# A change to a kernel

A Trainium2 kernel in raw Bass. Each change is traced through the code before it is run; then its result is given, and at the end why.

## The inputs

From the reference program:

~~~python
kernel_name = 'mk_cond_seq_d2_seqx_r8_99d3f7'
~~~

The reference program's inputs, by name, type and shape:

~~~text
x: float32 [8, 256, 128]
itok_B_34_63: int32 [8]
fside_Bx16xSxS_0: float32 [8, 16, 256, 256]
itok_B_0_15: int32 [8]
mask_Bx1xSxS_bk0: bool [8, 1, 256, 256]
L0_cond_W_ada: float32 [128, 256]
L0_cond_b_ada: float32 [256]
L0_cond_Wq: float32 [128, 128]
L0_cond_bq: float32 [128]
L0_cond_Wk: float32 [128, 128]
L0_cond_bk: float32 [128]
L0_cond_Wv: float32 [128, 128]
L0_cond_bv: float32 [128]
L0_cond_Wo: float32 [128, 128]
L0_cond_bo: float32 [128]
L0_cond_W1: float32 [128, 512]
L0_cond_b1: float32 [512]
L0_cond_W2: float32 [512, 128]
L0_cond_b2: float32 [128]
L0_cond_g2: float32 [128]
L0_cond_beta2: float32 [128]
L1_cond_down_W: float32 [32, 128]
L1_cond_down_b: float32 [32]
L1_cond_up_W: float32 [128, 32]
L1_cond_up_b: float32 [128]
L1_cond_expert_W: float32 [16, 32, 32]
L1_cond_expert_b: float32 [16, 32]
L1_cond_domain_emb: float32 [16, 32]
L1_cond_ln_gamma: float32 [128]
L1_cond_ln_beta: float32 [128]
~~~

## The kernel

This version passes the check below. Parts that the changes do not touch are left out, as marked.

~~~python
import concourse.bass as bass
from concourse import mybir
from contextlib import ExitStack
def cond_seq_kernel(nc, x, tstep, fside, domain, mask, wts, cols, rows, down, up, expert,
                    identf, identb, out):
    fp32 = mybir.dt.float32
    bf16 = mybir.dt.bfloat16
    i32 = mybir.dt.int32
    u8 = mybir.dt.uint8
    ALU = mybir.AluOpType
    ACT = mybir.ActivationFunctionType
    B, S, D = x.shape
    H = fside.shape[1]
    HD = D // H
    P = 128
    QT = S // P
    FF = 4
    A = down.shape[1]
    NE = 16
    G = 4
    NG = H // G
    QS = float(HD) ** -0.5
    EPS = 1e-5
    MASKED = -3.0e38
    RING = 8
    NPT = 8
    NPARTS = 3
    KROWS = NPARTS * NPARTS * HD
    LAG = 4
    VHEADS = [h for h in range(0, H, 2) if h != 12]
    MHEADS = (3, 5, 7, 9, 11, 13, 15)
# ... lines 32 to 34 left out
    RESCALE, STEPS_T = 4000.0, 100.0
    ROUND = 12582912.0
    ROUNDS = 3
    MAGIC = float(0x5F3759DF)
    parts_dram = nc.dram_tensor("parts_dram", [2, 2, NPARTS, HD, H, S], bf16).ap()
    ctx = ExitStack()
    with ctx:
        def sb(name, shape, dt=fp32):
            return ctx.enter_context(nc.sbuf_tensor(name, shape, dt))
        def sem(name):
            return ctx.enter_context(nc.semaphore(name))
        wts_sb = sb("wts_sb", [P, wts.shape[1]])
        WQ, WK, WV, WO = (wts_sb[:, i * D:(i + 1) * D] for i in range(4))
        WADA = wts_sb[:, 4 * D:6 * D]
# ... lines 49 to 53 left out
        def col(i, n=1, p=P):
            return cols_sb[0:p, i:i + n]
# ... lines 56 to 75 left out
        F = sb("F", [P, RING, G, QT, S])
        mx = sb("mx", [P, 2, QT, H])
        nanfix = sb("nanfix", [P, 2, QT, H])
        PT = sb("PT", [P, NPT, QT, S])
# ... lines 80 to 93 left out
        ghid = hid
        expert_sb = PT[0:A + 1, :, :, :].rearrange("p n t s -> p (n t s)")[:, 0:expert.shape[1]]
        eoT = PT[0:A + 1, 0:4, :, :].rearrange("p n t s -> p (n t) s")
        emb = sb("emb", [P, 8, B])
# ... lines 98 to 109 left out
        banks = [ctx.enter_context(nc.psum_tensor(f"bank{i}", [P, 512], fp32)) for i in range(8)]
        SB = banks[0:2]
        ZB = banks[2:4]
        CB = banks[4]
        MA, MB, MC = banks[5:8]
        GROUPS = [(i, i + 1) for i in range(0, B - 2, 2)] + [(B - 2,), (B - 1,)]
        SHARED = 2
        EB = ZB[0]
        UB = [ZB[1], SB[0], SB[1], CB, MB]
        def turned_ctx_banks(c):
            return SB if c == B - 1 else (MB, MC)
        names = """w_in w2_in w2_halved cols_in rows_in down_in up_in expert_in idf_in idb_in
# ... lines 122 to 125 left out
            nan_ready turned probs_ready ctx_done ctxA_ready tc_done rsum_fixed rsum_inv
            ctxn_ready tc2_done ctxT_ready o_done x2_ready stats2 y2_seed nt2_step z2_ready
            t2_done hT_ready ff1_done u_ready th_ready g_ready ff2_done x3_ready dn_done hid_ready
            ghid_ready eo_done eo_ready up_done st3_step y3_seed nt3_step y_step y_ready
            nmr_ready y_norm last_step last_ready
            out_done""".split()
        sm = {n: sem(n) for n in names}
# ... lines 133 to 139 left out
        STEPS = range(-1, B + 1)
        def item(n, back):
            return n - back if 0 <= n - back < B else None
        def turning(n, h):
            s = H * n + h - LAG
            return (s // H, s % H) if 0 <= s < B * H else None
        def using(n, h):
            if n == B:
                return {3: (B - 1, NG - 2), 5: (B - 1, NG - 1)}.get(h)
            s = H * n + h - LAG - (G - 1) - 2
            return (s // H, s % H // G) if 0 <= s < B * H and s % G == 0 else None
        def newton_seed(dve, mv, nt, stats_sem, seed_sem, v0, s0, n):
            dve.wait_ge(stats_sem, v0)
            nc.vector.tensor_scalar(nt[:, 2, :], mv, EPS, None, ALU.add).then_inc(seed_sem, 1)
            dve.wait_ge(seed_sem, s0 + 1)
            nc.vector.tensor_scalar(nt[:, 0, :], nt[:, 2, :], -0.5, None, ALU.mult).then_inc(seed_sem, 1)
            nc.vector.tensor_scalar(nt[:, 3, :].bitcast(i32), nt[:, 2, :].bitcast(i32), 1, None,
                                    ALU.logical_shift_right).then_inc(seed_sem, 1)
            dve.wait_ge(seed_sem, s0 + 3)
            nc.vector.tensor_scalar(nt[:, 1, :].bitcast(i32), nt[:, 3, :].bitcast(i32), -1.0, MAGIC,
                                    ALU.mult, ALU.add).then_inc(seed_sem, 1)
        def newton_round(dve, nt, step_sem, k):
            if k:
                dve.wait_ge(step_sem, 3 * k)
            nc.vector.tensor_tensor(out=nt[:, 2, :], in0=nt[:, 1, :], in1=nt[:, 1, :],
                                    op=ALU.mult).then_inc(step_sem, 1)
            dve.wait_ge(step_sem, 3 * k + 1)
            nc.vector.tensor_tensor(out=nt[:, 3, :], in0=nt[:, 2, :], in1=nt[:, 0, :],
                                    op=ALU.mult).then_inc(step_sem, 1)
            dve.wait_ge(step_sem, 3 * k + 2)
            nc.vector.scalar_tensor_tensor(nt[:, 1, :], nt[:, 3, :], 1.5, nt[:, 1, :],
                                           ALU.add, ALU.mult).then_inc(step_sem, 1)
        def newton_steps(dve, nt, seed_sem, s0, step_sem, k0):
            dve.wait_ge(seed_sem, s0)
            for r in range(ROUNDS):
                newton_round(dve, nt, step_sem, k0 + r)
        NSTEP = 3 * ROUNDS
        NSEED = 4
        @block.sync
        def _(sp):
            def load_x(b):
                sp.dma_start(x_sb[:, b, :, :], x[b].rearrange("(t p) d -> p t d", p=P)).then_inc(x_in[b], 16)
            def load_mask(b):
                if b >= 2:
                    sp.wait_ge(sm["maskb_ready"], b - 1)
                sp.dma_start(mask_sb[:, b % 2, :, :],
                             mask[b, 0].rearrange("(t p) k -> p t k", p=P)).then_inc(mask_in[b % 2], 16)
            def load_bias(b, g):
                r = (b * NG + g) % RING
                if b >= 2:
                    sp.wait_ge(sm["turned"], H * (b - 2) + G * (g + 1))
                sp.dma_start(F[:, r, :, :, :],
                             fside[b, G * g:G * (g + 1)].rearrange("h (t p) k -> p h t k", p=P)
                             ).then_inc(f_in[r], 16)
            sp.dma_start(emb_i[:, :], tstep.rearrange("(o b) -> o b", o=1).to_broadcast([P, B])
                         ).then_inc(sm["t_in"], 16)
            sp.dma_start(cols_sb[:, :], cols).then_inc(sm["cols_in"], 16)
            load_x(0)
            sp.dma_start(wts_sb[:, :6 * D], wts[:, :6 * D]).then_inc(sm["w_in"], 16)
            sp.dma_start(idf[:, :], identf).then_inc(sm["idf_in"], 16)
            load_mask(0)
            sp.dma_start(idb[:, :], identb).then_inc(sm["idb_in"], 16)
            load_bias(0, 0)
            for b in range(1, B):
                load_x(b)
            sp.dma_start(rows_sb[:, :, :], rows.rearrange("(o r) d -> o r d", o=1).to_broadcast([P, 3, D])
                         ).then_inc(sm["rows_in"], 16)
            sp.dma_start(dom_i[:, :], domain.rearrange("(o b) -> o b", o=1).to_broadcast([A + 1, B])
                         ).then_inc(sm["dom_in"], 16)
            sp.dma_start(expert_sb, expert).then_inc(sm["expert_in"], 16)
            for b in range(B):
                if b >= 1:
                    load_mask(b)
                    load_bias(b, 0)
                else:
                    sp.wait_ge(sm["stack_pads_set"], 1)
                for w in range(2):
                    sp.wait_ge(sm["parts_ready"], 2 * b + w + 1)
                    sp.dma_start(parts_dram[b % 2, w].rearrange("i d h s -> (d h) i s"),
                                 parts[:, w, :, :]).then_inc(parts_out[w], 16)
                if b >= 2:
                    sp.wait_ge(sm["scores_done"], H * (b - 1))
                pq = parts_dram[b % 2, 0].rearrange("i d h s -> (i d) (h s)")
                pk = parts_dram[b % 2, 1].rearrange("j d h s -> j d (h s)")
                sp.wait_ge(parts_out[0], 16 * (b + 1))
                sp.dma_start(qstack[0:KROWS, b % 2, :, :].rearrange("p h s -> p (h s)"),
                             pq.unsqueeze(0).to_broadcast([NPARTS, NPARTS * HD, H * S])
                             ).then_inc(q_in[b % 2], 16)
                sp.wait_ge(parts_out[1], 16 * (b + 1))
                for j in range(NPARTS):
                    sp.dma_start(kstack[j * NPARTS * HD:(j + 1) * NPARTS * HD, b % 2, :, :]
                                 .rearrange("p h s -> p (h s)"),
                                 pk[j].unsqueeze(0).to_broadcast([NPARTS, HD, H * S])
                                 ).then_inc(k_in[b % 2], 16)
                for g in range(1, NG):
                    load_bias(b, g)
                if b == 0:
                    sp.dma_start(wts_sb[:, 6 * D:], wts[:, 6 * D:]).then_inc(sm["w2_in"], 16)
                    sp.dma_start(down_sb[:, :], down).then_inc(sm["down_in"], 16)
                    sp.dma_start(up_sb[:, :], up).then_inc(sm["up_in"], 16)
            for q in (2, 3, 0, 1, 4):
                b0, nb = GROUPS[q][0], len(GROUPS[q])
                if q < SHARED:
                    sp.wait_ge(sm["y_ready"], q + 1)
                else:
                    sp.wait_ge(sm["last_ready"], QT * (b0 + nb - 2 * SHARED))
                sp.dma_start(out[b0:b0 + nb].rearrange("b (t p) d -> p (b t) d", p=P),
                             y[:, b0:b0 + nb, :, :].rearrange("p b t d -> p (b t) d")
                             ).then_inc(sm["out_done"], 16)
            sp.wait_ge(sm["out_done"], 16 * len(GROUPS))
        @block.gpsimd
        def _(pool):
            for st in (qstack, kstack):
                last = pool.memset(st[64:P, :, :, :].rearrange("p n h s -> p (n h s)").bitcast(i32), 0)
            last.then_inc(sm["stack_pads_set"], 1)
            pool.wait_ge(sm["stack_pads_set"], 1)
            pool.memset(vaug[:, :, :, :, :], 0.0).then_inc(sm["ones_set"], 1)
            pool.wait_ge(sm["ones_set"], 1)
            pool.memset(vaug[:, :, :, :, HD:HD + 1], 1.0).then_inc(sm["ones_set"], 1)
            def center(n, h):
                r = (n * NG + h // G) % RING
                pool.wait_ge(sm["scores_read"], H * n + h + 1)
                z = F[:, r, h % G, :, :]
                pool.tensor_tensor(out=z, in0=z, in1=mx[:, n % 2, :, h:h + 1].to_broadcast([P, QT, S]),
                                   op=ALU.subtract).then_inc(sm["pool_centered"], 1)
            def mask_scores(n, h):
                r = (n * NG + h // G) % RING
                pool.wait_ge(f_in[r], 16 * ((n * NG + h // G) // RING + 1))
                pool.wait_ge(sm["maskb_ready"], n + 1)
                z = F[:, r, h % G, :, :]
                pool.tensor_tensor(out=z, in0=z, in1=maskb[:, n % 2, :, :], op=ALU.add
                                   ).then_inc(sm["pool_masked"], 1)
            def nan_fix(n):
                if n >= 2:
                    pool.wait_ge(sm["rsum_fixed"], n - 1)
                pool.tensor_scalar(nanfix[:, n % 2, :, :], mx[:, n % 2, :, :], 2.0, 0.0,
                                   ALU.mult, ALU.mult).then_inc(sm["nan_ready"], 1)
            def qk_rest_out(b):
                pool.wait_ge(sm["qk_ready"], 4 * (b + 1))
                if b >= 1:
                    pool.wait_ge(sm["part2_ready"], b + 1)
                pool.tensor_tensor(out=qk_rest[:, :, :], in0=qkf[:, :, :], in1=parts[:, :, 0, :],
                                   op=ALU.subtract).then_inc(sm["rest_ready"], 1)
            def qk_part3(b, w):
                pool.wait_ge(sm["part2_ready"], b + 2)
                pool.tensor_tensor(out=parts[:, w, 2, :], in0=qk_rest[:, w, :], in1=parts[:, w, 1, :],
                                   op=ALU.subtract).then_inc(sm["parts_ready"], 1)
            def eo_ones(n):
                pool.wait_ge(sm["ctx_done"], NG * B)
                pool.wait_ge(sm["nan_ready"], B)
                pool.memset(eoT[A:A + 1, :, :], 1.0).then_inc(sm["pads_set"], 1)
                pool.wait_ge(sm["pads_set"], 1)
            def gamma_beta(j):
                yt = y[:, 2 * j:2 * j + 2, :, :].rearrange("p b t d -> p (b t) d")
                pool.wait_ge(sm["y_norm"], 2 * QT * (j + 1))
                pool.tensor_tensor(out=yt, in0=yt, in1=rows_sb[:, 1:2, :].to_broadcast([P, 2 * QT, D]),
                                   op=ALU.mult).then_inc(sm["y_step"], 1)
                pool.wait_ge(sm["y_step"], j + 1)
                pool.tensor_tensor(out=yt, in0=yt, in1=rows_sb[:, 2:3, :].to_broadcast([P, 2 * QT, D]),
                                   op=ALU.add).then_inc(sm["y_ready"], 1)
# ... lines 300 to 311 left out
            eo_ones(B)
            for j in range(SHARED):
                gamma_beta(j)
        @block.scalar
        def _(act):
# ... lines 317 to 322 left out
            def x1T_out(b):
                act.wait_ge(sm["t1_done"], b + 1)
                act.wait_ge(sm["ada_ready"], 2)
                if b >= 2:
                    act.wait_ge(sm["vp_done"], b - 1)
                nc.scalar.activation(x1T[:, b % 2, :], MA[:, 0:S], ACT.Identity, bias=ada[:, 1, b:b + 1],
                                     scale=ada[:, 0, b:b + 1]).then_inc(sm["x1T_ready"], 1)
            def residual_out(b):
                act.wait_ge(sm["x1T_ready"], b + 1)
                if b >= 3:
                    act.wait_ge(sm["o_done"], b - 2)
                nc.scalar.activation(x1bT[:, b % 3, :], x1T[:, b % 2, :], ACT.Identity, bias=col(BO)
                                     ).then_inc(sm["x1bT_ready"], 1)
            def mask_bias(b):
                act.wait_ge(mask_in[b % 2], 16 * (b // 2 + 1))
                if b >= 2:
                    act.wait_ge(sm["scores_done"], H * (b - 1))
                    act.wait_ge(sm["pool_masked"], len(MHEADS) * (b - 1))
                nc.scalar.activation(maskb[:, b % 2, :, :], mask_sb[:, b % 2, :, :], ACT.Copy,
                                     scale=MASKED).then_inc(sm["maskb_ready"], 1)
            def qk_out(b):
                act.wait_ge(sm["qkp_done"], b + 1)
                if b >= 1:
                    act.wait_ge(sm["rest_ready"], b + 1)
                    for w in range(2):
                        act.wait_ge(parts_out[w], 16 * b)
                for w, bias, scale in ((0, qbias[:, :], QS), (1, col(BK), 1.0)):
                    for dst in (qkf[:, w, :], parts[:, w, 0, :]):
                        nc.scalar.activation(dst, MA[:, w * S:(w + 1) * S], ACT.Identity, bias=bias, scale=scale
                                             ).then_inc(sm["qk_ready"], 1)
            def probs(c, h):
                k = H * c + h
                act.wait_ge(sm["turned"], k + 1)
                if k == 0:
                    act.wait_ge(sm["wsel_mm"], 1)
                if k >= NPT:
                    act.wait_ge(sm["ctx_done"], (k - NPT) // G + 1)
                nc.scalar.activation(PT[:, k % NPT, :, :], ZB[k % 2][:, :].rearrange("p (t q) -> p t q", t=QT),
                                     ACT.Exp).then_inc(sm["probs_ready"], 1)
            def ctxA_out(c, j):
                act.wait_ge(sm["ctx_done"], NG * c + 2 * (j + 1))
                if c >= 1:
                    act.wait_ge(sm["tc_done"], 2 * c)
                nc.scalar.activation(ctxA[:, 2 * j:2 * j + 2, :],
                                     CB[:, :].rearrange("p (g q) -> p g q", g=2), ACT.Copy
                                     ).then_inc(sm["ctxA_ready"], 1)
            def ctxT_out(c):
                act.wait_ge(sm["tc2_done"], c + 1)
                if c >= 1:
                    act.wait_ge(sm["o_done"], c)
                nc.scalar.activation(ctxT[:, :], MB[:, 0:S], ACT.Copy).then_inc(sm["ctxT_ready"], 1)
            def x2_out(c):
                act.wait_ge(sm["o_done"], c + 1)
                if c >= 2:
                    act.wait_ge(sm["ff2_done"], c - 1)
                nc.scalar.activation(x2[:, c % 2, :, :], MC[:, 0:S].rearrange("p (t d) -> p t d", t=QT),
                                     ACT.Copy).then_inc(sm["x2_ready"], 1)
            def hT_out(c):
                act.wait_ge(sm["t2_done"], c + 1)
                if c >= 1:
                    act.wait_ge(sm["ff1_done"], 2 * c)
                nc.scalar.activation(hT[:, :], MB[:, S:2 * S], ACT.Identity, bias=col(BETA2), scale=col(G2)
                                     ).then_inc(sm["hT_ready"], 1)
            def th_out(c, j):
                act.wait_ge(sm["u_ready"], 2 * c + j + 1)
                if c >= 1:
                    act.wait_ge(sm["g_ready"], 2 * (c - 1) + j + 1)
                nc.scalar.activation(th[:, 2 * j:2 * j + 2, :], u[:, 2 * j:2 * j + 2, :], ACT.Tanh,
                                     scale=0.851).then_inc(sm["th_ready"], 1)
            def x3_out(c):
                act.wait_ge(sm["ff2_done"], c + 1)
                nc.scalar.activation(x3T[:, c, :], MA[:, 0:S], ACT.Identity, bias=col(B2)
                                     ).then_inc(sm["x3_ready"], 1)
            def hid_out(c):
                act.wait_ge(sm["dn_done"], c + 1)
                nc.scalar.activation(hid[:, c, :], MA[0:A, S:2 * S], ACT.Identity, bias=col(DOWNB, 1, A)
                                     ).then_inc(sm["hid_ready"], 1)
            def gelu(j):
                for b in GROUPS[j]:
                    act.wait_ge(sm["hid_ready"], b + 1)
                    nc.scalar.activation(ghid[:, b, :], hid[:, b, :], ACT.Gelu).then_inc(sm["ghid_ready"], 1)
            def eo_out(j):
                act.wait_ge(sm["eo_done"], j + 1)
                act.wait_ge(sm["ctx_done"], NG * B)
                for b in GROUPS[j]:
                    nc.scalar.activation(eoT[0:A, b, :], EB[0:A, (b % 2) * S:(b % 2 + 1) * S], ACT.Identity,
                                         bias=bsel[:, b:b + 1]).then_inc(sm["eo_ready"], 1)
            def norm3_out(j):
                act.wait_ge(sm["nmr_ready"], 1)
                for i in range(2 * QT * j, 2 * QT * (j + 1)):
                    t = i % (2 * QT)
                    nc.scalar.activation(y[:, i // QT, i % QT, :], UB[j][:, t * D:(t + 1) * D], ACT.Identity,
                                         bias=nmr3[:, i:i + 1], scale=nt3[:, 1, i:i + 1]
                                         ).then_inc(sm["y_norm"], 1)
            table = {0: [(x1T_out, -1)], 2: [(hT_out, 2), (qk_out, -1)],
                     6: [(lambda c: th_out(c, 0), 2)], 7: [(lambda c: th_out(c, 1), 2)],
                     5: [(residual_out, -1)], 9: [(mask_bias, -1)], 10: [(x3_out, 2), (ctxT_out, 1)],
                     12: [(x2_out, 1)], 13: [(hid_out, 2)]}
            y2, z = B - 2, B - 1
            drain = {(B, 3): [(hT_out, y2)],
                     (B, 5): [(gelu, 0), (th_out, y2, 0), (ctxT_out, z), (th_out, y2, 1), (eo_out, 0),
                              (x2_out, z), (gelu, 1), (eo_out, 1), (gelu, 2), (x3_out, y2), (hT_out, z), (hid_out, y2),
                              (gelu, 3), (eo_out, 2), (th_out, z, 0), (eo_out, 3), (th_out, z, 1),
                              (x3_out, z), (hid_out, z), (gelu, 4), (norm3_out, 0), (eo_out, 4), (norm3_out, 1)]}
            for n in STEPS:
                for h in range(H):
                    t = turning(n, h)
                    if t is not None:
                        probs(*t)
                    w = using(n, h)
                    if w is not None and w[1] % 2 == 1:
                        ctxA_out(w[0], w[1] // 2)
                    for f, back in table.get(h, []) if n < B else []:
                        c = item(n, back)
                        if c is not None:
                            f(c)
                    for f, *args in drain.get((n, h), []):
                        f(*args)
        @block.vector
        def _(dve):
            def stats1(t0, t1):
                for t in range(t0, t1):
                    if t % QT == 0:
                        dve.wait_ge(x_in[t // QT], 16)
                    nc.vector.bn_stats(st1[:, t, :], x_sb[:, t // QT, t % QT, :]).then_inc(sm["stats1"], 1)
                for t in range(t0, t1):
                    dve.wait_ge(sm["stats1"], t0 + t + 1)
                    nc.vector.bn_aggr(mv1[:, t, :], st1[:, t, :]).then_inc(sm["stats1"], 1)
            dve.wait_ge(sm["t_in"], 16)
            dve.wait_ge(sm["cols_in"], 16)
            nc.vector.tensor_copy(emb[:, 0, :], emb_i[:, :]).then_inc(sm["emb_x"], 1)
            dve.wait_ge(sm["emb_x"], 1)
            nc.vector.tensor_scalar(emb[:, 1, :], emb[:, 0, :], RESCALE / STEPS_T, None, ALU.mult
                                    ).then_inc(sm["emb_x"], 1)
            dve.wait_ge(sm["emb_x"], 2)
            nc.vector.tensor_scalar(emb[:, 0, :], emb[:, 1, :], col(FREQ), None, ALU.mult
                                    ).then_inc(sm["emb_x"], 1)
            dve.wait_ge(sm["emb_x"], 3)
            chain = [0]
            def link(ins, s="emb_silu"):
                chain[0] += 1
                ins.then_inc(sm[s], 1)
                dve.wait_ge(sm[s], chain[0])
            link(nc.vector.tensor_scalar(emb[:, 1, :], emb[:, 0, :], 1.0 / 6.283185307179586, col(PHASE),
                                         ALU.mult, ALU.add))
            link(nc.vector.tensor_scalar(emb[:, 2, :], emb[:, 1, :], ROUND, ROUND, ALU.add, ALU.subtract))
            for tau in (TAU1, TAU2, TAU3):
                link(nc.vector.scalar_tensor_tensor(emb[:, 0, :], emb[:, 2, :], -tau, emb[:, 0, :],
                                                    ALU.mult, ALU.add))
            nc.vector.tensor_scalar(emb[:, 1, :], col(PHASE).to_broadcast([P, B]), 6.283185307179586, None,
                                    ALU.mult).then_inc(sm["emb_x"], 1)
            dve.wait_ge(sm["emb_x"], 4)
            nc.vector.tensor_tensor(out=emb[:, 5, :], in0=emb[:, 0, :], in1=emb[:, 1, :], op=ALU.add
# ... lines 476 to 479 left out
            def norm1(b):
                if b >= 2:
                    dve.wait_ge(sm["t1_done"], b - 1)
                dve.wait_ge(sm["nt1_step"], NSTEP * (1 if b == 0 else 2))
                for t in range(QT):
                    k = b * QT + t
                    last = nc.vector.tensor_scalar(z1[:, b % 2, t, :], x_sb[:, b, t, :], mv1[:, k, 0:1],
                                                   nt1[:, 1, k:k + 1], ALU.subtract, ALU.mult)
                last.then_inc(sm["z1_ready"], 1)
# ... lines 489 to 517 left out
            def dlink(ins):
                dchain[0] += 1
                ins.then_inc(sm["dom_ready"], 1)
                dve.wait_ge(sm["dom_ready"], dchain[0])
# ... lines 522 to 553 left out
            def center(n, h):
                r = (n * NG + h // G) % RING
                dve.wait_ge(sm["scores_read"], H * n + h + 1)
                for t in range(QT):
                    z = F[:, r, h % G, t, :]
                    last = nc.vector.tensor_scalar(z, z, mx[:, n % 2, t, h:h + 1], None, ALU.subtract)
                last.then_inc(sm["vec_centered"], 1)
            def v_out(b):
                dve.wait_ge(sm["vp_done"], b + 1)
                dve.wait_ge(sm["rows_in"], 16)
                dve.wait_ge(sm["ones_set"], 2)
                if b >= 2:
                    dve.wait_ge(sm["ctx_done"], NG * (b - 1))
                for t in range(QT):
                    last = nc.vector.tensor_tensor(
                        out=vaug[:, b % 2, t, :, 0:HD],
                        in0=MA[:, t * D:(t + 1) * D].rearrange("p (h d) -> p h d", h=H),
                        in1=rows_sb[:, 0, :].rearrange("p (h d) -> p h d", h=H), op=ALU.add)
                last.then_inc(sm["v_ready"], 1)
            def norm_ctx(c):
                dve.wait_ge(sm["tc_done"], 2 * (c + 1))
                dve.wait_ge(sm["nan_ready"], c + 1)
# ... lines 576 to 589 left out
                last.then_inc(sm["ctxn_ready"], 1)
            def stats2(c):
                dve.wait_ge(sm["x2_ready"], c + 1)
                if c >= 1:
                    dve.wait_ge(sm["z2_ready"], c)
                for t in range(QT):
                    nc.vector.bn_stats(st2[:, t, :], x2[:, c % 2, t, :]).then_inc(sm["stats2"], 1)
                for t in range(QT):
                    dve.wait_ge(sm["stats2"], 2 * QT * c + QT + t)
                    nc.vector.bn_aggr(mv2[:, c % 2, t, :], st2[:, t, :]).then_inc(sm["stats2"], 1)
                newton_seed(dve, mv2[:, c % 2, :, 1], nt2, sm["stats2"], sm["y2_seed"], 2 * QT * (c + 1),
                            NSEED * c, QT)
            def round2(c, r):
                if r == 0:
                    dve.wait_ge(sm["y2_seed"], NSEED * (c + 1))
                newton_round(dve, nt2, sm["nt2_step"], ROUNDS * c + r)
            def norm2(c):
                dve.wait_ge(sm["nt2_step"], NSTEP * (c + 1))
                if c >= 1:
                    dve.wait_ge(sm["t2_done"], c)
                for t in range(QT):
                    last = nc.vector.tensor_scalar(z2[:, t, :], x2[:, c % 2, t, :], mv2[:, c % 2, t, 0:1],
                                                   nt2[:, 1, t:t + 1], ALU.subtract, ALU.mult)
                last.then_inc(sm["z2_ready"], 1)
            def u_out(c, j):
                dve.wait_ge(sm["ff1_done"], 2 * c + j + 1)
                if c >= 1:
                    dve.wait_ge(sm["ff2_done"], c)
                nc.vector.tensor_tensor(out=u[:, 2 * j:2 * j + 2, :],
                                        in0=(MB, MC)[j][:, :].rearrange("p (f s) -> p f s", f=2),
                                        in1=col(B1 + 2 * j, 2).unsqueeze(2).to_broadcast([P, 2, S]),
                                        op=ALU.add).then_inc(sm["u_ready"], 1)
            def halve_w2(n):
                dve.wait_ge(sm["w2_in"], 16)
                nc.vector.tensor_scalar(W2, W2, 0.5, None, ALU.mult).then_inc(sm["w2_halved"], 1)
            def g_out(c, j):
                dve.wait_ge(sm["th_ready"], 2 * c + j + 1)
                uu = u[:, 2 * j:2 * j + 2, :]
                nc.vector.scalar_tensor_tensor(uu, th[:, 2 * j:2 * j + 2, :], 1.0, uu, ALU.add, ALU.mult
                                               ).then_inc(sm["g_ready"], 1)
            def qk_part2(b):
                dve.wait_ge(sm["rest_ready"], b + 2)
                nc.vector.tensor_copy(parts[:, :, 1, :], qk_rest[:, :, :]).then_inc(sm["part2_ready"], 1)
            def group_tiles(q):
                k0 = QT * GROUPS[q][0]
                return range(k0, k0 + QT * len(GROUPS[q]))
            def up_tile(q, i):
                return UB[q][:, (i % (2 * QT)) * D:(i % (2 * QT) + 1) * D]
            def norm3_stats(q):
                dve.wait_ge(sm["up_done"], q + 1)
                tiles = group_tiles(q)
                for i in tiles:
                    nc.vector.bn_stats(st3[:, i, :], up_tile(q, i)).then_inc(sm["st3_step"], 1)
                for i in tiles:
                    dve.wait_ge(sm["st3_step"], tiles.start + i + 1)
                    nc.vector.bn_aggr(mv3[:, i, :], st3[:, i, :]).then_inc(sm["st3_step"], 1)
            RUNS = [(0, QT * (B - 1)), (QT * (B - 1), QT * B)]
            def norm3_seed(r):
                t0, t1 = RUNS[r]
                newton_seed(dve, mv3[:, t0:t1, 1], nt3[:, :, t0:t1], sm["st3_step"], sm["y3_seed"], 2 * t1,
                            NSEED * r, t1 - t0)
            def norm3_rounds(r):
                t0, t1 = RUNS[r]
                newton_steps(dve, nt3[:, :, t0:t1], sm["y3_seed"], NSEED * (r + 1), sm["nt3_step"], ROUNDS * r)
            def norm3_offset(m):
                dve.wait_ge(sm["nt3_step"], NSTEP)
                nc.vector.scalar_tensor_tensor(nmr3[:, 0:m], mv3[:, 0:m, 0], -1.0, nt3[:, 1, 0:m],
                                               ALU.mult, ALU.mult).then_inc(sm["nmr_ready"], 1)
            def norm3_gamma(q):
                for i in group_tiles(q):
                    nc.vector.scalar_tensor_tensor(y[:, i // QT, i % QT, :], up_tile(q, i), mv3[:, i, 0:1],
                                                   rows_sb[:, 1, :], ALU.subtract, ALU.mult
                                                   ).then_inc(sm["last_step"], 1)
            def norm3_beta(q, r):
                dve.wait_ge(sm["nt3_step"], NSTEP * (r + 1))
                for i in group_tiles(q):
                    dve.wait_ge(sm["last_step"], i - 2 * QT * SHARED + 1)
                    yt = y[:, i // QT, i % QT, :]
                    nc.vector.scalar_tensor_tensor(yt, yt, nt3[:, 1, i:i + 1], rows_sb[:, 2, :],
                                                   ALU.mult, ALU.add).then_inc(sm["last_ready"], 1)
            table = {0: [(lambda c: round2(c, 2), 2), (norm2, 2)], 4: [(lambda c: u_out(c, 0), 2)],
                     5: [(qk_part2, -1)], 6: [(lambda c: u_out(c, 1), 2), (v_out, 0)],
                     7: [(lambda c: g_out(c, 0), 2)], 8: [(lambda c: g_out(c, 1), 2)],
                     9: [(norm_ctx, 1)], 12: [(norm1, -2)], 13: [(stats2, 1)],
                     14: [(lambda c: round2(c, 0), 1)], 15: [(lambda c: round2(c, 1), 1)]}
            y2, z = B - 2, B - 1
            drain = {(0, 15): [(halve_w2, 0)],
                     (B, 0): [(round2, y2, 2), (norm2, y2), (u_out, y2, 0), (norm_ctx, z), (u_out, y2, 1), (g_out, y2, 0),
                              (g_out, y2, 1), (stats2, z), (round2, z, 0), (round2, z, 1), (round2, z, 2),
                              (norm2, z), (norm3_stats, 0), (norm3_stats, 1), (u_out, z, 0), (u_out, z, 1),
                              (g_out, z, 0), (g_out, z, 1), (norm3_stats, 2), (norm3_stats, 3), (norm3_seed, 0),
                              (norm3_rounds, 0), (norm3_offset, 2 * QT * SHARED), (norm3_gamma, 2),
                              (norm3_gamma, 3), (norm3_beta, 2, 0), (norm3_beta, 3, 0),
                              (norm3_stats, 4), (norm3_seed, 1), (norm3_gamma, 4), (norm3_rounds, 1),
                              (norm3_beta, 4, 1)]}
            for n in STEPS:
                for h in range(H):
                    c = item(n, 0)
                    if c is not None:
                        scores(c, h)
                        if h - 1 in VHEADS:
                            center(c, h - 1)
                    for f, back in table.get(h, []) if n < B else []:
                        c = item(n, back)
                        if c is not None and not (f is qk_part2 and c == 0):
                            f(c)
                    for f, *args in drain.get((n, h), []):
                        f(*args)
        @block.tensor
        def _(pe):
            mm = nc.tensor.matmul
            def turn(dst, src, start=True, stop=True):
                return mm(dst, src, idf[:, :], start=start, stop=stop, is_transpose=True)
            def turn_z1(b):
                pe.wait_ge(sm["z1_ready"], b + 1)
                if b == 0:
                    pe.wait_ge(sm["idf_in"], 16)
                if b >= 2:
                    pe.wait_ge(sm["v_ready"], b - 1)
                if b >= 4:
                    pe.wait_ge(sm["hid_ready"], b - 3)
                for t in range(QT):
                    last = turn(MA[:, t * P:(t + 1) * P], z1[:, b % 2, t, :])
                last.then_inc(sm["t1_done"], 1)
            def project_qk(b):
                pe.wait_ge(sm["x1T_ready"], b + 1)
                mm(MA[:, 0:S], WQ, x1T[:, b % 2, :], start=True, stop=True)
                mm(MA[:, S:2 * S], WK, x1T[:, b % 2, :], start=True, stop=True).then_inc(sm["qkp_done"], 1)
            def project_v(b):
                pe.wait_ge(sm["qk_ready"], 4 * min(b + 2, B))
                for t in range(QT):
                    last = mm(MA[:, t * D:(t + 1) * D], x1T[:, b % 2, t * P:(t + 1) * P], WV, start=True, stop=True)
                last.then_inc(sm["vp_done"], 1)
            def score(n, h):
                bank = SB[h % 2]
                if h == 0:
                    pe.wait_ge(sm["maskb_ready"], n + 1)
                    pe.wait_ge(q_in[n % 2], 16 * (n // 2 + 1))
                    pe.wait_ge(k_in[n % 2], 16 * NPARTS * (n // 2 + 1))
                    if n == 0:
                        pe.wait_ge(sm["idb_in"], 16)
                if H * n + h >= 2:
                    pe.wait_ge(sm["scores_read"], H * n + h - 1)
                masked = h not in MHEADS
# ... lines 734 to 770 left out
                pe.wait_ge(sm["ctxA_ready"], 2 * (c + 1))
                if c == 0:
                    pe.wait_ge(sm["wsel_ready"], 2)
                else:
                    if c < B - 1:
                        pe.wait_ge(sm["u_ready"], 2 * c)
                    else:
                        pe.wait_ge(sm["scores_read"], H * B)
                for t in range(QT):
                    for g in range(NG):
                        last = turn(turned_ctx_banks(c)[t][:, g * P:(g + 1) * P], ctxA[:, g, t * P:(t + 1) * P])
                    last.then_inc(sm["tc_done"], 1)
            def turn_ctxn(c):
                pe.wait_ge(sm["ctxn_ready"], c + 1)
                if c == B - 1:
                    pe.wait_ge(sm["u_ready"], 2 * c - 1)
                for t in range(QT):
                    last = turn(MB[:, t * P:(t + 1) * P], ctxn[:, t, :])
                last.then_inc(sm["tc2_done"], 1)
            def out_project(c):
                pe.wait_ge(sm["ctxT_ready"], c + 1)
                pe.wait_ge(sm["x1bT_ready"], c + 1)
                if c == B - 1:
                    pe.wait_ge(sm["u_ready"], 2 * c)
                for t in range(QT):
                    o = MC[:, t * D:(t + 1) * D]
                    mm(o, ctxT[:, t * P:(t + 1) * P], WO, start=True, stop=False)
                    last = turn(o, x1bT[:, c % 3, t * P:(t + 1) * P], start=False, stop=True)
                last.then_inc(sm["o_done"], 1)
            def turn_z2(c):
                pe.wait_ge(sm["z2_ready"], c + 1)
                for t in range(QT):
                    last = turn(MB[:, S + t * P:S + (t + 1) * P], z2[:, t, :])
                last.then_inc(sm["t2_done"], 1)
            def ff1(c, j):
                if j == 0:
                    pe.wait_ge(sm["hT_ready"], c + 1)
                else:
                    pe.wait_ge(sm["x2_ready"], c + 1)
                for i in range(2):
                    f = 2 * j + i
                    last = mm((MB, MC)[j][:, i * S:(i + 1) * S], W1[:, f * P:(f + 1) * P], hT[:, :],
                              start=True, stop=True)
                last.then_inc(sm["ff1_done"], 1)
            def ff2(c):
                pe.wait_ge(sm["g_ready"], 2 * (c + 1))
                if c == 0:
                    pe.wait_ge(sm["w2_halved"], 1)
                pe.wait_ge(sm["v_ready"], min(c + 3, B))
                for f in range(FF):
                    mm(MA[:, 0:S], W2[:, f * P:(f + 1) * P], u[:, f, :], start=(f == 0), stop=False)
                for t in range(QT):
                    last = turn(MA[:, t * P:(t + 1) * P], x2[:, c % 2, t, :], start=False, stop=(t == QT - 1))
                last.then_inc(sm["ff2_done"], 1)
            def down_project(c):
                pe.wait_ge(sm["x3_ready"], c + 1)
                if c == 0:
                    pe.wait_ge(sm["down_in"], 16)
                mm(MA[0:A, S:2 * S], down_sb[:, :], x3T[:, c, :], start=True, stop=True).then_inc(sm["dn_done"], 1)
            pe.wait_ge(sm["w_in"], 16)
            pe.wait_ge(sm["emb_silu"], 8)
            mm(MC[:, 0:B], WADA[:, 0:D], emb[:, 7, :], start=True, stop=True)
            mm(MC[:, B:2 * B], WADA[:, D:2 * D], emb[:, 7, :], start=True, stop=True).then_inc(sm["ada_mm"], 1)
            turn_z1(0)
            project_qk(0)
            pe.wait_ge(sm["expert_in"], 16)
            pe.wait_ge(sm["dom_ready"], 6)
            pe.wait_ge(sm["ada_ready"], 2)
            for o in range(A):
                mm(MC[0:A, o * B:(o + 1) * B], expert_sb[:, o * A:(o + 1) * A], dom[:, 4, :],
                   start=True, stop=True)
            mm(MC[0:A, A * B:A * B + B], expert_sb[:, A * A:A * A + A], dom[:, 4, :], start=True, stop=False)
            mm(MC[0:A, A * B:A * B + B], expert_sb[:, A * A + A:A * A + 2 * A], dom[:, 3, :],
               start=False, stop=True).then_inc(sm["wsel_mm"], 1)
            def expert(j):
                if j == 0:
                    pe.wait_ge(sm["probs_ready"], H * B)
                else:
                    pe.wait_ge(sm["eo_ready"], GROUPS[j][0])
                for b in GROUPS[j]:
                    pe.wait_ge(sm["ghid_ready"], b + 1)
                    last = mm(EB[0:A, (b % 2) * S:(b % 2 + 1) * S], wsel[:, b, :], ghid[:, b, :],
                              start=True, stop=True)
                last.then_inc(sm["eo_done"], 1)
            def up_project(j):
                if j == 0:
                    pe.wait_ge(sm["up_in"], 16)
                    pe.wait_ge(sm["pads_set"], 1)
                    pe.wait_ge(sm["probs_ready"], H * B)
                if j == 1:
                    pe.wait_ge(sm["ctxn_ready"], B)
                if j == 3:
                    pe.wait_ge(sm["ctxA_ready"], 2 * B)
                if j == 4:
                    pe.wait_ge(sm["u_ready"], 2 * B)
                for b in GROUPS[j]:
                    pe.wait_ge(sm["eo_ready"], b + 1)
                    for t in range(QT):
                        o = UB[j][:, (b % 2 * QT + t) * D:(b % 2 * QT + t + 1) * D]
                        mm(o, eoT[:, b, t * P:(t + 1) * P], up_sb[:, :], start=True, stop=False)
                        last = turn(o, x3T[:, b, t * P:(t + 1) * P], start=False, stop=True)
                last.then_inc(sm["up_done"], 1)
            table = {0: [(turn_z1, -1)], 2: [(turn_z2, 2), (project_qk, -1)], 4: [(lambda c: ff1(c, 0), 2)],
                     5: [(lambda c: ff1(c, 1), 2), (project_v, 0)], 8: [(turn_ctx, 1)],
                     10: [(ff2, 2), (turn_ctxn, 1)], 12: [(out_project, 1)], 13: [(down_project, 2)]}
            y2, z = B - 2, B - 1
            drain = {(B, 3): [(turn_z2, y2)],
                     (B, 5): [(ff1, y2, 0), (turn_ctx, z), (ff1, y2, 1), (turn_ctxn, z), (expert, 0),
                              (out_project, z), (up_project, 0), (expert, 1), (ff2, y2), (up_project, 1),
                              (turn_z2, z), (down_project, y2), (ff1, z, 0), (ff1, z, 1),
                              (expert, 2), (expert, 3), (up_project, 2), (up_project, 3), (ff2, z), (down_project, z),
                              (expert, 4), (up_project, 4)]}
            for n in STEPS:
                for h in range(H):
                    c = item(n, 0)
                    if c is not None:
                        score(c, h)
                    t = turning(n, h)
                    if t is not None:
                        turn_scores(*t)
                    w = using(n, h)
                    if w is not None:
                        context(*w)
                    for f, back in table.get(h, []) if n < B else []:
                        c = item(n, back)
                        if c is not None and not (f in (turn_z1, project_qk) and c == 0):
                            f(c)
                    for f, *args in drain.get((n, h), []):
                        f(*args)
def kernel(**inputs):
    import math
    import ml_dtypes
    import numpy as np
    import concourse.bacc as bacc
    from concourse import mybir
    from concourse.bass_utils import run_bass_kernel_spmd
    a = {k: np.asarray(v) for k, v in inputs.items()}
    f32 = np.float32
    B, S, D = a["x"].shape
    H = a["fside_Bx16xSxS_0"].shape[1]
    A = a["L1_cond_down_W"].shape[0]
    NE = a["L1_cond_expert_W"].shape[0]
    P, half = 128, D // 2
    freqs = np.exp(np.arange(half, dtype=f32) * f32(-math.log(10000.0) / (half - 1))).astype(f32)
    freq = np.concatenate([freqs, freqs])
    phase = np.concatenate([np.zeros(half, f32), np.full(half, 0.25, f32)])
    ecol = np.full(P, -1.0, f32)
    ecol[:NE] = np.arange(NE)
    L0 = lambda n: a["L0_cond_" + n]
    L1 = lambda n: a["L1_cond_" + n]
    w2 = L0("W2").reshape(4, P, D).transpose(1, 0, 2).reshape(P, 4 * D)
    by_dim = lambda v: v.reshape(*v.shape[:-1], H, D // H).swapaxes(-1, -2).reshape(v.shape)
    wts = np.concatenate([by_dim(L0("Wq")), by_dim(L0("Wk")), L0("Wv"), L0("Wo"), L0("W_ada"), L0("W1"), w2], axis=1)
    downb = np.zeros(P, f32)
    downb[:A] = L1("down_b")
    cols = np.stack([L0("b_ada")[:D], L0("b_ada")[D:], by_dim(L0("bq")), by_dim(L0("bk")), L0("g2"), L0("beta2"), L0("b2"),
                     freq, phase, ecol, downb, L0("bo"), *L0("b1").reshape(4, P)], axis=1)
    rows = np.stack([L0("bv"), L1("ln_gamma"), L1("ln_beta")])
    expert = np.zeros((A + 1, A * A + 2 * A), f32)
    expert[:NE, :A * A] = L1("expert_W").reshape(NE, A * A)
    expert[A, :A * A] = np.eye(A, dtype=f32).reshape(-1)
    expert[:NE, A * A:A * A + A] = L1("expert_b")
    expert[:NE, A * A + A:] = L1("domain_emb")
    up = np.concatenate([L1("up_W").T, L1("up_b")[None, :]], axis=0)
    arrays = {
        "x": a["x"], "tstep": a["itok_B_34_63"], "fside": a["fside_Bx16xSxS_0"], "domain": a["itok_B_0_15"],
        "mask": a["mask_Bx1xSxS_bk0"], "wts": wts, "cols": cols, "rows": rows,
        "down": L1("down_W").T, "up": up, "expert": expert,
        "identf": np.eye(P, dtype=f32), "identb": np.eye(P, dtype=f32).astype(ml_dtypes.bfloat16),
    }
    nc = bacc.Bacc("TRN2", target_bir_lowering=False, num_devices=1)
    named, args = {}, []
    for name, v in arrays.items():
        v = np.ascontiguousarray(v)
        named[f"in_{name}"] = v
        args.append(nc.dram_tensor(f"in_{name}", v.shape, mybir.dt.from_np(v.dtype), kind="ExternalInput").ap())
    args.append(nc.dram_tensor("out_0", (B, S, D), mybir.dt.float32, kind="ExternalOutput").ap())
# ... lines 948 to 951 left out
~~~

## The check

Each version is built for the chip and then run in the instruction-level simulator with its race detector on. The run must end, and the outputs must be finite and agree with the reference within bounds. A version can fail by a data race, a semaphore race, a deadlock, NaN or inf, wrong values, a read of memory that it has not written, or a refusal by the build. The simulator fills memory that was never written with NaN and refuses most reads of bytes that still belong to an earlier tile.

## Change 1, to the kernel above

~~~diff
--- before.py
+++ after.py
@@ -237,7 +237,7 @@
                     sp.dma_start(wts_sb[:, 6 * D:], wts[:, 6 * D:]).then_inc(sm["w2_in"], 16)
                     sp.dma_start(down_sb[:, :], down).then_inc(sm["down_in"], 16)
                     sp.dma_start(up_sb[:, :], up).then_inc(sm["up_in"], 16)
-            for q in (2, 3, 0, 1, 4):
+            for q in (0, 2, 1, 3, 4):
                 b0, nb = GROUPS[q][0], len(GROUPS[q])
                 if q < SHARED:
                     sp.wait_ge(sm["y_ready"], q + 1)
@@ -421,9 +421,10 @@
             y2, z = B - 2, B - 1
             drain = {(B, 3): [(hT_out, y2)],
                      (B, 5): [(gelu, 0), (th_out, y2, 0), (ctxT_out, z), (th_out, y2, 1), (eo_out, 0),
-                              (x2_out, z), (gelu, 1), (eo_out, 1), (gelu, 2), (x3_out, y2), (hT_out, z), (hid_out, y2),
-                              (gelu, 3), (eo_out, 2), (th_out, z, 0), (eo_out, 3), (th_out, z, 1),
-                              (x3_out, z), (hid_out, z), (gelu, 4), (norm3_out, 0), (eo_out, 4), (norm3_out, 1)]}
+                              (x2_out, z), (gelu, 1), (eo_out, 1), (gelu, 2), (x3_out, y2), (hT_out, z),
+                              (th_out, z, 0), (th_out, z, 1), (hid_out, y2), (gelu, 3), (eo_out, 2), (x3_out, z),
+                              (eo_out, 3), (norm3_out, 0), (hid_out, z), (gelu, 4), (eo_out, 4),
+                              (norm3_out, 1)]}
             for n in STEPS:
                 for h in range(H):
                     t = turning(n, h)
@@ -643,7 +644,7 @@
                 for i in tiles:
                     dve.wait_ge(sm["st3_step"], tiles.start + i + 1)
                     nc.vector.bn_aggr(mv3[:, i, :], st3[:, i, :]).then_inc(sm["st3_step"], 1)
-            RUNS = [(0, QT * (B - 1)), (QT * (B - 1), QT * B)]
+            RUNS = [(0, 2 * QT * SHARED), (2 * QT * SHARED, QT * B)]
             def norm3_seed(r):
                 t0, t1 = RUNS[r]
                 newton_seed(dve, mv3[:, t0:t1, 1], nt3[:, :, t0:t1], sm["st3_step"], sm["y3_seed"], 2 * t1,
@@ -660,8 +661,8 @@
                     nc.vector.scalar_tensor_tensor(y[:, i // QT, i % QT, :], up_tile(q, i), mv3[:, i, 0:1],
                                                    rows_sb[:, 1, :], ALU.subtract, ALU.mult
                                                    ).then_inc(sm["last_step"], 1)
-            def norm3_beta(q, r):
-                dve.wait_ge(sm["nt3_step"], NSTEP * (r + 1))
+            def norm3_beta(q):
+                dve.wait_ge(sm["nt3_step"], NSTEP * 2)
                 for i in group_tiles(q):
                     dve.wait_ge(sm["last_step"], i - 2 * QT * SHARED + 1)
                     yt = y[:, i // QT, i % QT, :]
@@ -674,14 +675,14 @@
                      14: [(lambda c: round2(c, 0), 1)], 15: [(lambda c: round2(c, 1), 1)]}
             y2, z = B - 2, B - 1
             drain = {(0, 15): [(halve_w2, 0)],
-                     (B, 0): [(round2, y2, 2), (norm2, y2), (u_out, y2, 0), (norm_ctx, z), (u_out, y2, 1), (g_out, y2, 0),
-                              (g_out, y2, 1), (stats2, z), (round2, z, 0), (round2, z, 1), (round2, z, 2),
-                              (norm2, z), (norm3_stats, 0), (norm3_stats, 1), (u_out, z, 0), (u_out, z, 1),
-                              (g_out, z, 0), (g_out, z, 1), (norm3_stats, 2), (norm3_stats, 3), (norm3_seed, 0),
-                              (norm3_rounds, 0), (norm3_offset, 2 * QT * SHARED), (norm3_gamma, 2),
-                              (norm3_gamma, 3), (norm3_beta, 2, 0), (norm3_beta, 3, 0),
+                     (B, 0): [(round2, y2, 2), (norm2, y2), (u_out, y2, 0), (norm_ctx, z), (u_out, y2, 1),
+                              (g_out, y2, 0), (g_out, y2, 1), (stats2, z), (round2, z, 0), (round2, z, 1),
+                              (round2, z, 2), (norm2, z), (norm3_stats, 0), (norm3_stats, 1), (u_out, z, 0),
+                              (u_out, z, 1), (g_out, z, 0), (g_out, z, 1), (norm3_seed, 0),
+                              (norm3_rounds, 0), (norm3_offset, 2 * QT * SHARED),
+                              (norm3_stats, 2), (norm3_gamma, 2), (norm3_stats, 3), (norm3_gamma, 3),
                               (norm3_stats, 4), (norm3_seed, 1), (norm3_gamma, 4), (norm3_rounds, 1),
-                              (norm3_beta, 4, 1)]}
+                              (norm3_beta, 2), (norm3_beta, 3), (norm3_beta, 4)]}
             for n in STEPS:
                 for h in range(H):
                     c = item(n, 0)
@@ -876,9 +877,9 @@
             y2, z = B - 2, B - 1
             drain = {(B, 3): [(turn_z2, y2)],
                      (B, 5): [(ff1, y2, 0), (turn_ctx, z), (ff1, y2, 1), (turn_ctxn, z), (expert, 0),
-                              (out_project, z), (up_project, 0), (expert, 1), (ff2, y2), (up_project, 1),
-                              (turn_z2, z), (down_project, y2), (ff1, z, 0), (ff1, z, 1),
-                              (expert, 2), (expert, 3), (up_project, 2), (up_project, 3), (ff2, z), (down_project, z),
+                              (out_project, z), (up_project, 0), (expert, 1), (ff2, y2), (turn_z2, z),
+                              (up_project, 1), (ff1, z, 0), (ff1, z, 1), (down_project, y2), (expert, 2),
+                              (ff2, z), (expert, 3), (up_project, 2), (down_project, z), (up_project, 3),
                               (expert, 4), (up_project, 4)]}
             for n in STEPS:
                 for h in range(H):
~~~

### Trace

1. The diff, in order.
 - SP: output order becomes `(0, 2, 1, 3, 4)`. It touches `out`, `y`, `y_ready`, `last_ready` and `out_done`.
 - ACT drain: both `th_out(z)` move ahead of `hid_out(y2)`, `x3_out(z)` ahead of `eo_out(3)`, and `norm3_out(0)` ahead of `hid_out(z)`. It touches th, MA, hid, EB, eoT and y.
 - `RUNS` is split at `2 * QT * SHARED`. It touches nt3, mv3, `st3_step`, `y3_seed` and `nt3_step`.
 - `norm3_beta` loses its argument `r` and always waits `NSTEP * 2`.
 - DVE drain: seed and rounds 0 run after stats 1, then stats 2, gamma 2, stats 3, gamma 3, stats 4, seed 1, gamma 4, rounds 1 and the three betas.
 - PE drain: `turn_z2(z)` before `up_project(1)`, `down_project(y2)` after both `ff1(z)`, and `ff2(z)` before `expert(3)`. It touches MA, MB, MC, EB and UB.

2. Sizes. `UB` has five entries, one per group, and the reordered tuple names groups 0 to 4, so B = 8. GROUPS = (0,1), (2,3), (4,5), (6,), (7,). MA is used as `[0:S]` and `[S:2*S]` of 512 columns, so S = 256 and QT = 2. y2 = 6, z = 7. Tiles are 0-3, 4-7, 8-11, 12-13 and 14-15.

3. SP order. q=0 waits `y_ready` 1 and q=2 waits `last_ready` 2*(4+2-4) = 4. q=1 waits `y_ready` 2, q=3 waits 2*(6+1-4) = 6, and q=4 waits 8. Are any of these producers dependent on an output? No engine waits on `out_done` except SP at the end, for 80. Nothing circular arises.

4. `RUNS`. Run 0 is (0, 8): its seed waits `st3_step` 16, and groups 0 and 1 give 8 tiles times 2 = 16. Run 1 is (8, 16): it waits 32, the total after group 4. Its seed base is 4, and its rounds k = 3, 4, 5 wait from 9 and end at 18. `norm3_beta` waits 18, which is that total. `norm3_offset(8)` waits 9 and reads tiles 0 to 7 only. ACT reads `nt3[:, 1, i]` for i up to 7 while run 1 writes tiles 8 to 15, so the bytes are disjoint. The counts hold.

5. Does the new DVE order keep mv3 complete before each reader? For `norm3_stats(2)`, tiles.start = 8 and `st3_step` stands at 16. Four `bn_stats` take it to 20. The `bn_aggr` for i = 8, 9, 10, 11 wait `tiles.start + i + 1` = 17, 18, 19, 20, and their own increments lead to 24. No wait in this function asks for more than 20.

6. The next call is `norm3_gamma(2)`. Its first instruction reads `mv3[:, i, 0:1]` with i = 8 as a pointer scalar. The function body contains no `wait_ge` at all; the increments on `last_step` come after the reads. Thus the write of `mv3[:, 8, :]` by `bn_aggr` (increment 21) and this read have only queue order between them. The same holds for i = 9, 10, 11 with increments 22, 23, 24.

7. Was this closed before? In the old order `norm3_seed(0)` stood between them, and `dve.wait_ge(stats_sem, v0)` had v0 = 28, covering all the aggregates of groups 2 and 3. The move of seed 0 to t1 = 8 took that wait away.

8. Does queue order suffice on VectorE? The Trainium skill, on VectorE's perf modes, says the DRAIN does not make a same-engine read-after-write safe, and measured stale [P,1] scalar operands where the consumer directly follows. It also says one intervening DVE op removed the staleness. Here three instructions sit between each aggregate and its gamma, so stale values on the chip are unlikely. That is a measurement about values, though, not a semaphore ordering. The printed code waits for equal distances: `bn_stats` 8 and `bn_aggr` 8 are also separated by three instructions and still carry wait 17. Wrong numbers therefore do not follow, but an unordered pair does.

9. Group 3: `norm3_stats(3)` starts at 24, its stats reach 26, the waits are 12+12+1 = 25 and 26, and the aggregates give 27 and 28. `norm3_gamma(3)` reads `mv3[:, 12]` and `[:, 13]` with nothing waiting for 27 or 28. This is the same gap. For group 4 `norm3_seed(1)` waits 32 before `norm3_gamma(4)`, which closes it there.

10. PE and MA. `down_project(y2)` writes `MA[0:A, S:2*S]`, which `hid_out(6)` reads after `dn_done` 7. Next on PE come `expert(2)` (waits `eo_ready` 4 and `ghid_ready` 5, 6) and `ff2(z)` (waits `g_ready` 16 and `v_ready` 8). Does any of these imply `hid_ready` 7? `g_ready` 16 needs `th_ready` 16, but ACT now issues `(th_out, z, 1)` ahead of `(hid_out, y2)`. `ghid_ready` 6 comes from `gelu(2)`, earlier still. None implies it.

11. So `ff2(7)` may write `MA[:, 0:S]` while ACT reads `MA[0:A, S:2*S]`. The columns differ, but 512 fp32 columns are one bank and the partitions 0 to A-1 share a quadrant. The Trainium skill on PSUM states that two engines on one bank and quadrant at the same time collide even at disjoint columns. Formerly `expert(3)` preceded `ff2(z)` and its `ghid_ready` 7 supplied the order. This is a second conflict.

12. Is there a deadlock before either place? PE `up_project(1)` needs `eo_ready` 4, from `eo_out(1)`, which ACT reaches before `hT_out(z)`. `turn_z2(z)` needs `norm2(z)`, which DVE issues before stats 0. `hT_out(z)` needs `turn_z2(z)`. `th_out(z, ·)` needs `u_out(z, ·)`, after stats 1, which `up_project(1)` feeds. `ff2(z)` needs `g_out(z, ·)`. `expert(3)` needs `eo_out(2)`, after `gelu(3)` and `hid_out(y2)`, both already fed. `x3_out(z)` follows `ff2(z)`. `norm3_out(0)` needs `nmr_ready`, produced before stats 2. Every chain advances.

13. Other reuse. `expert(3)` overwrites EB after `eo_ready` 6. `down_project(z)` overwrites the hid half after `ghid_ready` 7, taken in `expert(3)`. `ff2(z)` follows `x3_ready` 7, taken in `down_project(y2)`. These are ordered. `context`, `score`, `turn_scores` and the body of `norm_ctx` are partly left out; neither finding needs them.

14. Weighing. The missing wait for `st3_step` 24 before `norm3_gamma(2)` holds on every schedule, and the one for 28 repeats it. The MA bank overlap is possible and lies earlier in time. Both are unordered accesses of the same memory, so the forecast is that the race detector stops this version, while the values would likely be right.

Verdict before the run: it fails with a data race (chance of passing: 6 in 100).

### Result

The version failed with a data race.

~~~text
PsumBankConflict: PSUM bank conflict (core 0): PE WRITE(bank5) and the earlier Activation READ(bank5) both use PSUM bank 5, partitions 0-31, and nothing orders them: the earlier instruction is Activation instruction #267 and engine PE is only synchronized with Activation instructions through #266.
Prior Instruction I-1366 : ACT Activation wait:S[dn_done]>=7 out=[dt.float32@hid_set+1536:[[2048, 32], [1, 256]]] in=[dt.float32@bank5_set+256:[[512, 32], [1, 256]], dt.float32@cols_sb_set+10:[[16, 32], [1, 1]], 1, 0] func=ActivationFunctionType.Identity  update:S[hid_ready]++1
Current Instruction I-4915 :  PE Matmult wait:S[v_ready]>=8 out=[dt.float32@bank5_set:[[512, 128], [1, 256]]] in=[dt.float32@u_set:[[1024, 128], [1, 256]], dt.float32@wts_sb_set+1280:[[1792, 128], [1, 128]]] start_tensor_calc=True stop_tensor_calc=False tile_size=(128, 128) tile_position=(0, 0) 
~~~

## Trying a fix

Steps 10 and 11 found it: I-4915 is `ff2(7)` writing bank5, MA; Activation #267, I-1366, is `hid_out(6)` after `dn_done` 7. PE knows Activation only through #266. `ff2` must wait for `hid_ready` 7; `norm3_gamma` needs the aggregate waits of steps 6 and 9.

~~~diff
--- before.py
+++ after.py
@@ -658,4 +658,5 @@
                                                ALU.mult, ALU.mult).then_inc(sm["nmr_ready"], 1)
             def norm3_gamma(q):
+                dve.wait_ge(sm["st3_step"], 2 * group_tiles(q).stop)
                 for i in group_tiles(q):
                     nc.vector.scalar_tensor_tensor(y[:, i // QT, i % QT, :], up_tile(q, i), mv3[:, i, 0:1],
@@ -819,4 +820,6 @@
                     pe.wait_ge(sm["w2_halved"], 1)
                 pe.wait_ge(sm["v_ready"], min(c + 3, B))
+                if c == B - 1:
+                    pe.wait_ge(sm["hid_ready"], c)
                 for f in range(FF):
                     mm(MA[:, 0:S], W2[:, f * P:(f + 1) * P], u[:, f, :], start=(f == 0), stop=False)
~~~

`hid_ready` 7 is the increment of `hid_out(6)`, so MA is read before `ff2(7)` writes it. Its input comes from `down_project(y2)`, earlier on PE, and its ACT predecessors need only earlier PE work, so no cycle forms. The gamma waits are 24, 28 and 32, exactly the increments issued by then. The remaining risk is another unordered pair in the reordered tail or in left-out lines; the printed bank reuses appear ordered. Chance of passing: 88 in 100.

The patched version passed the check.

The pass confirms that the waits for `hid_ready` 7 and for `st3_step` 24, 28 and 32 leave no report and no deadlock; the patched version was not run on a chip. It cures the bank conflict and keeps the change's new order. On MA it gives up only the overlap of `ff2(7)` with `hid_out(6)`; on VectorE `norm3_gamma` now also waits for its aggregates to complete. The `norm3_gamma` line was not tested alone, and its wait for 32 repeats the one in `norm3_seed(1)`.

## Why change 1 failed

Two engines that access one PSUM bank in the same 32-partition quadrant need an order, even at disjoint columns; the message and the Trainium skill's PSUM page both give this rule. Before change 1 several waits supplied it, among them the `ghid_ready` 7 wait of `(expert, 3)`, and on ACT `(hid_out, y2)` ahead of `(th_out, z, 1)`, which put `g_ready` 16 after the read. By that page a real overlap on a chip raises `PSUM_COLLISION` and can return wrong data.

The trace in hindsight. The forecast of a data race was right. Steps 10 and 11 decided it, and they hold: they name the exact pair, the missing `hid_ready` 7 and the shared bank.

The `norm3_gamma` gap of steps 6 to 9 was not reported, since the run stopped earlier. The failing version has it by the printed code, and the patched version closes it. What that gap alone would do was not run. Neither finding rested on left-out lines.

To carry over. When drain entries are reordered on several queues, list for each PSUM bank and 32-partition quadrant the accesses of the other engines, reads and writes alike, and recount which remaining wait orders each of them, disjoint columns included. When a call such as a seed moves, check which later reads relied on its wait.
